# A change to a kernel

A Trainium2 kernel in Tile for eight cores. Each change is traced through the code before it is run; then its result is given, and at the end why.

## The inputs

From the reference program:

~~~python
kernel_name = 'mk_seq_postln_d1_jaxref_r4_9d5e8f'
~~~

The reference program's inputs, by name, type and shape, before any split over the cores:

~~~text
L0_attn_hidden_states: bfloat16 [1, 2048, 512]
L0_attn_Wq: bfloat16 [512, 2048]
L0_attn_bq: bfloat16 [2048]
L0_attn_Wcmp: bfloat16 [512, 1]
L0_attn_bcmp: bfloat16 [1]
L0_attn_Wk: bfloat16 [512, 128]
L0_attn_bk: bfloat16 [128]
L0_attn_Wv: bfloat16 [512, 128]
L0_attn_bv: bfloat16 [128]
L0_attn_Wlk: bfloat16 [512, 2048]
L0_attn_blk: bfloat16 [2048]
L0_attn_Wlv: bfloat16 [512, 2048]
L0_attn_blv: bfloat16 [2048]
L0_attn_qn_w: bfloat16 [128]
L0_attn_kn_w: bfloat16 [128]
L0_attn_Wo: bfloat16 [2048, 512]
L0_attn_bo: bfloat16 [512]
L0_ffn_gate_w: bfloat16 [16, 512]
L0_ffn_expert_bias: bfloat16 [16]
L0_ffn_w1: bfloat16 [16, 512, 352]
L0_ffn_w2: bfloat16 [16, 352, 512]
L0_ffn_w3: bfloat16 [16, 512, 352]
L0_ffn_sw1: bfloat16 [512, 704]
L0_ffn_sw2: bfloat16 [704, 512]
L0_ffn_sw3: bfloat16 [512, 704]
~~~

## The kernel

This version passes the check below.

~~~python
from concourse import mybir
import concourse.bass as bass
import numpy as np
import ml_dtypes
A = mybir.AluOpType
ACT = mybir.ActivationFunctionType
X = mybir.AxisListType.X
BF = mybir.dt.bfloat16
F = mybir.dt.float32
ALL = ("core_a", "core_b", "hbm")
RG = [list(range(8))]
NEG = -1e30
NT = 16
NA = 14
def input_shard_spec():
    col = (None, ALL)
    return {
        "L0_attn_Wq": col,
        "L0_attn_Wlk": col,
        "L0_attn_Wlv": col,
        "L0_attn_bq": (ALL,),
        "L0_attn_blk": (ALL,),
        "L0_attn_blv": (ALL,),
    }
def _tables():
    half = 32
    inv = 1.0 / 10000.0 ** (np.arange(half, dtype=np.float32) * np.float32(2.0 / 64))
    inv = inv.astype(np.float32)
    def cs(pos):
        ang = pos.astype(np.float32)[..., None] * inv
        c, s = np.cos(ang), np.sin(ang)
        cc = np.concatenate([c, c], -1)
        ss = np.concatenate([-s, s], -1)
        return cc, ss
    p = np.arange(128)[:, None]
    cc, ss = cs(np.arange(NT)[None, :] * 128 + p)
    ce, se = cs((np.arange(4)[None, :] * 128 + p + 1) * 4 - 1)
    return cc, ss, ce, se
def kernel(tc, ins, outs):
    nc = tc.nc
    out = outs[0][:]
    bf = ml_dtypes.bfloat16
    g = {k[3:]: v[:] for k, v in ins.items()}
    x = g["attn_hidden_states"][0]
    def inline(a, name):
        return nc.inline_tensor(np.ascontiguousarray(a), name=name)
    ccn, ssn, cen, sen = _tables()
    q_ = np.arange(128)[:, None]
    k_ = np.arange(128)[None, :]
    mprev = np.where(k_ >= q_, 0.0, NEG)
    mcur = np.where(k_ <= q_, 0.0, NEG)
    cmask = np.where(np.arange(32)[None, :] * 4 + 3 <= q_, 0.0, NEG)
    bmask = (q_ // 4 == np.arange(32)[None, :]).astype(np.float32)
    e0 = np.zeros((128, 128)); e0[0] = 1.0
    ident = np.eye(128)
    cb = np.concatenate([ident, 0.5 * ident, e0, mprev, mcur, cmask, bmask], 1).astype(bf)
    cb_d = inline(cb, "cb")
    tabd = inline(np.stack([ccn, ssn], 2).astype(np.float32), "tab")
    tabed = inline(np.stack([cen, sen], 2).astype(np.float32), "tabe")
    idf_d = inline(np.eye(128, dtype=np.float32), "idf")
    pid = nc.sync.partition_id()
    tt, ts = nc.vector.tensor_tensor, nc.vector.tensor_scalar
    def collective(o, i, **kw):
        with tc.collective(replica_groups=RG, shared_outs=[o], sems=1) as cc:
            (r,) = cc.sems
            n = cc.remote_dma_broadcast_einops(o, i, remote_sem=r, **kw)
            cc.wait_inc(r, n, acquire=[o])
    with (
        tc.sbuf_pool(name="keep", bufs=1) as K,
        tc.sbuf_pool(name="kwk", bufs=2) as KW,
        tc.tile_pool(name="dr", bufs=1, space=bass.MemoryType.DRAM) as DR,
        tc.psum_pool(name="ps", bufs=1) as PS,
    ):
        def pR(shape, dt=F):
            return PS.tile(shape, dt, tag="R", bufs=3, name="pR")
        def pS(shape, dt=F):
            return PS.tile(shape, dt, tag="S", bufs=2, name="pS")
        def pQ(shape, dt=F):
            return PS.tile(shape, dt, tag="Q", bufs=2, name="pQ")
        def pL(shape, dt=F):
            return PS.tile(shape, dt, tag="L", bufs=1, name="pL")
        cbt = K.tile([128, cb.shape[1]], BF, name="cbt")
        ide, idh, e0t = cbt[:, 0:128], cbt[:, 128:256], cbt[:, 256:384]
        mloc, cmk, bmk = cbt[:, 384:640], cbt[:, 640:672], cbt[:, 672:704]
        idf = K.tile([128, 128], F, name="idf")
        mhalf = K.tile([128, 8], F, name="mhalf")
        wo = K.tile([128, 16, 512], BF, name="wo")
        w1a = K.tile([128, 4, 2816], BF, name="w1a")
        w3a = K.tile([128, 4, 2816], BF, name="w3a")
        w2a = K.tile([128, NA, 512], BF, name="w2a")
        s1 = K.tile([128, 4, 704], BF, name="s1")
        s3 = K.tile([128, 4, 704], BF, name="s3")
        s2 = K.tile([128, 6, 512], BF, name="s2")
        rctx = [K.tile([128, 8, 256], BF, name=f"rctx{r}") for r in range(2)]
        xres = K.tile([128, 2, 512], BF, name="xres")
        bot = K.tile([128, 512], BF, name="bot")
        gw = K.tile([16, 512], BF, name="gw")
        gwT = K.tile([128, 4, 16], F, name="gwT")
        eb = K.tile([128, 16], BF, name="eb")
        x1, x1T, cwb = [], [], []
        def post_tiles(P, r):
            x1.append(P.tile([128, 512], F, name=f"x1_{r}"))
            x1T.append(P.tile([128, 4, 128], BF, name=f"x1T{r}"))
            cwb.append(P.tile([128, 16, 128], BF, name=f"cwb{r}"))
        post_tiles(K, 0)
        cwd = [DR.tile([16, 128], BF, name=f"cwd{r}") for r in range(2)]
        w2v = g["ffn_w2"].rearrange("e h d -> (e h) d").rearrange("(k p) d -> p k d", p=128)
        def layernorm(o, s):
            st6 = KW.tile([128, 6], F, tag="st6", name="st6")
            mv = KW.tile([128, 2], F, tag="mv", name="mv")
            rs = KW.tile([128, 1], F, tag="rs", name="rs")
            nc.vector.bn_stats(out=st6[:], in_=s)
            nc.vector.bn_aggr(out=mv[:], in_=st6[:])
            ts(out=rs[:], in0=mv[:, 1:2], scalar1=1e-5, scalar2=None, op0=A.add)
            nc.gpsimd.tensor_tensor(out=rs[:], in0=rs[:], in1=mhalf[:, 0:1], op=A.pow)
            ts(out=o, in0=s, scalar1=mv[:, 0:1], scalar2=rs[:], op0=A.subtract, op1=A.mult)
        def post(r):
            p = pR([128, 512]) if r else pQ([128, 512])
            for R_ in range(8):
                for h in range(2):
                    nc.tensor.matmul(p[:], lhsT=rctx[r][:, R_, 128 * h:128 * h + 128], rhs=wo[:, 2 * R_ + h], start=(R_ == 0 and h == 0), stop=False)
                if R_ % 2:
                    yield
            nc.tensor.matmul(p[:], lhsT=e0t, rhs=bot[:], start=False, stop=True)
            sres = KW.tile([128, 512], F, tag="sres", bufs=1, name="sres")
            tt(out=sres[:], in0=p[:], in1=xres[:, r], op=A.add)
            layernorm(x1[r][:], sres[:])
            yield
            pt = pR([128, 4, 128])
            for k in range(4):
                nc.tensor.transpose(pt[:, k], x1[r][:, 128 * k:128 * k + 128], idf[:])
            x1Tf = KW.tile([128, 4, 128], F, tag="x1Tf", bufs=1, name="x1Tf")
            nc.scalar.copy(out=x1T[r][:], in_=pt[:])
            nc.vector.tensor_copy(out=x1Tf[:], in_=pt[:])
            yield
            pg = pR([128, 16])
            for k in range(4):
                nc.tensor.matmul(pg[:], lhsT=x1Tf[:, k], rhs=gwT[:, k], start=(k == 0), stop=(k == 3))
            sc = KW.tile([128, 16], F, tag="sc", name="sc")
            ts(out=sc[:], in0=pg[:], scalar1=-80.0, scalar2=-1.0, op0=A.max, op1=A.mult)
            nc.scalar.activation(out=sc[:], in_=sc[:], func=ACT.Exp)
            ts(out=sc[:], in0=sc[:], scalar1=1.0, scalar2=None, op0=A.add)
            nc.vector.reciprocal(out=sc[:], in_=sc[:])
            sb = KW.tile([128, 16], F, tag="sb", name="sb")
            tt(out=sb[:], in0=sc[:], in1=eb[:], op=A.add)
            gp = KW.tile([128, 8], F, tag="gp", name="gp")
            nc.vector.memset(gp[:], NEG)
            nc.vector.reduce_max(out=gp[:, 0:4], in_=sb[:].rearrange("p (a b) -> p a b", b=4), axis=X)
            t8 = KW.tile([128, 8], F, tag="t8", name="t8")
            nc.vector.max(out=t8[:], in_=gp[:])
            gm = KW.tile([128, 4], F, tag="gm", name="gm")
            ts(out=gm[:], in0=gp[:, 0:4], scalar1=t8[:, 1:2], scalar2=None, op0=A.is_ge)
            ts(out=gm[:], in0=gm[:], scalar1=1e30, scalar2=NEG, op0=A.mult, op1=A.add)
            sb4 = sb[:].rearrange("p (a b) -> p a b", b=4)
            tt(out=sb4, in0=sb4, in1=gm[:].unsqueeze(2).to_broadcast([128, 4, 4]), op=A.add)
            t82 = KW.tile([128, 8], F, tag="t82", name="t82")
            nc.vector.max(out=t82[:], in_=sb[:])
            den = KW.tile([128, 1], F, tag="den", name="den")
            cw = KW.tile([128, 16], F, tag="cw", name="cw")
            nc.vector.scalar_tensor_tensor(out=cw[:], in0=sb[:], scalar=t82[:, 3:4], in1=sc[:], op0=A.is_ge, op1=A.mult, accum_out=den[:])
            nc.vector.reciprocal(out=den[:], in_=den[:])
            ts(out=cw[:], in0=cw[:], scalar1=den[:], scalar2=None, op0=A.mult)
            yield
            pcw = pR([16, 128])
            nc.tensor.transpose(pcw[:], cw[:], idf[:])
            cwT = KW.tile([16, 128], BF, tag="cwT", name="cwT")
            nc.vector.tensor_copy(out=cwT[:], in_=pcw[:])
            nc.sync.dma_start(out=cwd[r][:], in_=cwT[:])
            nc.sync.dma_start(out=cwb[r][:], in_=cwd[r][:].partition_broadcast(128))
        with (
            tc.sbuf_pool(name="att", bufs=1) as T,
            tc.sbuf_pool(name="wk", bufs=2) as W,
        ):
            wqkv = T.tile([128, 4, 768], BF, name="wqkv")
            wkv = T.tile([128, 4, 256], BF, name="wkv")
            wc = T.tile([128, 4, 1], BF, name="wc")
            brow = T.tile([128, 768 + 256], BF, name="brow")
            wn = T.tile([128, 2, 128], BF, name="wn")
            wn2 = T.tile([128, 2, 2, 64], F, name="wn2")
            ckT = T.tile([128, 512], BF, name="ckT")
            cv = T.tile([128, 4, 128], BF, name="cv")
            ctxT = [T.tile([128, 8, 256], BF, name=f"ctxT{r}") for r in range(2)]
            psp_bufs = [T.tile([128, 2, 512], BF, name=f"psp{i}") for i in range(2)]
            xv = x.rearrange("(t p) d -> p t d", p=128)
            xn, tabs, ft = [None] * 4, [None] * 4, [None] * NT
            def load_chunk(c):
                s4 = slice(4 * c, 4 * c + 4)
                xn[c] = W.tile([128, 4, 512], BF, tag="xn", bufs=2, name="xn")
                nc.sync.dma_start(out=xn[c][:], in_=xv[:, s4])
            def load_tab(c):
                tabs[c] = W.tile([128, 4, 2, 64], F, tag="tab", bufs=2, name="tab")
                nc.sync.dma_start(out=tabs[c][:], in_=tabd[:][:, 4 * c:4 * c + 4])
            nc.vector.memset(mhalf[:], -0.5)
            nc.gpsimd.memset(brow[:], 0.0)
            nc.scalar.dma_start(out=cbt[:], in_=cb_d[:])
            load_chunk(0)
            nc.scalar.dma_start(out=wc[:], in_=g["attn_Wcmp"].rearrange("(k p) o -> p k o", p=128))
            nc.scalar.dma_start(out=idf[:], in_=idf_d[:])
            for i, (n, w) in enumerate((("bq", "Wq"), ("blk", "Wlk"), ("blv", "Wlv"))):
                nc.sync.dma_start(out=wqkv[:, :, 256 * i:256 * i + 256], in_=g["attn_" + w].rearrange("(k p) d -> p k d", p=128))
            nc.scalar.dma_start(out=wn[:, 0], in_=g["attn_qn_w"].partition_broadcast(128))
            nc.scalar.dma_start(out=wn[:, 1], in_=g["attn_kn_w"].partition_broadcast(128))
            for i, n in enumerate(("bq", "blk", "blv")):
                nc.scalar.dma_start(out=brow[0:1, 256 * i:256 * i + 256], in_=g["attn_" + n].unsqueeze(0))
            load_tab(0)
            for i, n in enumerate(("k", "v")):
                nc.sync.dma_start(out=wkv[:, :, 128 * i:128 * i + 128], in_=g["attn_W" + n].rearrange("(k p) d -> p k d", p=128))
            for i, n in enumerate(("k", "v")):
                nc.sync.dma_start(out=brow[0:1, 768 + 128 * i:768 + 128 * i + 128], in_=g["attn_b" + n].unsqueeze(0))
            tabe = T.tile([128, 4, 2, 64], F, name="tabe")
            nc.sync.dma_start(out=tabe[:], in_=tabed[:])
            load_chunk(1)
            load_tab(1)
            nc.gpsimd.memset(bot[:], 0.0)
            for i in range(2):
                nc.gpsimd.tensor_copy(out=wn2[:, i, 0], in_=wn[:, i, 0:64])
                nc.gpsimd.tensor_copy(out=wn2[:, i, 1, 0:32], in_=wn[:, i, 32:64])
                nc.gpsimd.tensor_copy(out=wn2[:, i, 1, 32:64], in_=wn[:, i, 0:32])
            def fold(t):
                c, tl = t // 4, t % 4
                ft[t] = W.tile([128, 2, 2, 64], F, tag="ft", bufs=3, name="ft")
                nc.gpsimd.tensor_tensor(out=ft[t][:], in0=tabs[c][:, tl].unsqueeze(1).to_broadcast([128, 2, 2, 64]), in1=wn2[:], op=A.mult)
            xT = [None] * 4
            def load_late(i):
                if i == 0:
                    nc.sync.dma_start(out=bot[0:1, :], in_=g["attn_bo"].unsqueeze(0))
                    nc.sync.dma_start(out=eb[:], in_=g["ffn_expert_bias"].partition_broadcast(128))
                    nc.sync.dma_start(out=gw[:], in_=g["ffn_gate_w"])
                    nc.sync.dma_start(out=wo[:], in_=g["attn_Wo"].rearrange("(k p) d -> p k d", p=128))
                    nc.sync.dma_start(out=xres[:, 0], in_=x[bass.ds(pid * 128, 128), :])
                    nc.sync.dma_start(out=xres[:, 1], in_=x[bass.ds(pid * 128 + 1024, 128), :])
                elif i == 1:
                    nc.sync.dma_start(out=s1[:], in_=g["ffn_sw1"].rearrange("(k p) h -> p k h", p=128))
                    nc.sync.dma_start(out=s3[:], in_=g["ffn_sw3"].rearrange("(k p) h -> p k h", p=128))
                    nc.sync.dma_start(out=s2[:, 0:5], in_=g["ffn_sw2"][0:640].rearrange("(k p) d -> p k d", p=128))
                    nc.sync.dma_start(out=s2[0:64, 5], in_=g["ffn_sw2"][640:704])
                    for e in range(8):
                        for d, s in ((w1a, "ffn_w1"), (w3a, "ffn_w3")):
                            nc.sync.dma_start(out=d[:, :, 352 * e:352 * e + 352], in_=g[s][e].rearrange("(k p) h -> p k h", p=128))
                    nc.sync.dma_start(out=w2a[:], in_=w2v[:, 0:NA])
            def chunk(c):
                xT[c] = W.tile([128, 4, 512], BF, tag="xT", bufs=2, name="xT")
                for t2 in range(2):
                    p = pR([128, 4, 256], BF)
                    for i in range(2):
                        for k in range(4):
                            nc.tensor.transpose(p[:, k, 128 * i:128 * i + 128], xn[c][:, 2 * t2 + i, 128 * k:128 * k + 128], ide)
                    if t2 == 0 or c == 0:
                        nc.vector.tensor_copy(out=xT[c][:, :, 256 * t2:256 * t2 + 256], in_=p[:])
                    else:
                        nc.scalar.copy(out=xT[c][:, :, 256:512], in_=p[:])
                    if t2 == 0:
                        yield
            def compress(c):
                pl = pR([128, 4])
                for t in range(4):
                    for k in range(4):
                        nc.tensor.matmul(pl[:, t:t + 1], lhsT=xT[c][:, k, 128 * t:128 * t + 128], rhs=wc[:, k, :], start=(k == 0), stop=(k == 3))
                L = W.tile([128, 4], F, tag="L", name="L")
                nc.vector.tensor_copy(out=L[:], in_=pl[:])
                yield
                yield
                plt = pR([4, 128])
                nc.tensor.transpose(plt[:], L[:], idf[:])
                LT = W.tile([4, 32, 4], F, tag="LT", name="LT")
                mg = W.tile([4, 32], F, tag="mg", name="mg")
                v = plt[:].rearrange("p (a b) -> p a b", b=4)
                nc.vector.reduce_max(out=mg[:], in_=v, axis=X)
                tt(out=LT[:], in0=v, in1=mg[:].unsqueeze(2).to_broadcast([4, 32, 4]), op=A.subtract)
                nc.scalar.activation(out=LT[:], in_=LT[:], func=ACT.Exp)
                yield
                nc.vector.reduce_sum(out=mg[:], in_=LT[:], axis=X)
                nc.vector.reciprocal(out=mg[:], in_=mg[:])
                tt(out=LT[:], in0=LT[:], in1=mg[:].unsqueeze(2).to_broadcast([4, 32, 4]), op=A.mult)
                yield
                pw = pR([128, 4])
                nc.tensor.transpose(pw[:], LT[:].rearrange("p a b -> p (a b)"), idf[0:4, 0:4])
                wt = W.tile([128, 4], F, tag="wt", name="wt")
                nc.vector.tensor_copy(out=wt[:], in_=pw[:])
                Ws = W.tile([128, 4, 32], BF, tag="Ws", name="Ws")
                tt(out=Ws[:], in0=bmk.unsqueeze(1).to_broadcast([128, 4, 32]), in1=wt[:].unsqueeze(2).to_broadcast([128, 4, 32]), op=A.mult)
                yield
                yield
                pe = pR([128, 4, 128])
                for k in range(4):
                    for t in range(4):
                        nc.tensor.matmul(pe[:, k, 32 * t:32 * t + 32], lhsT=xn[c][:, t, 128 * k:128 * k + 128], rhs=Ws[:, t, :], start=True, stop=True)
                ET = W.tile([128, 4, 128], BF, tag="ET", name="ET")
                nc.scalar.copy(out=ET[:], in_=pe[:])
                yield
                yield
                p = pR([128, 256])
                for k in range(4):
                    nc.tensor.matmul(p[:], lhsT=ET[:, k], rhs=wkv[:, k, :], start=(k == 0), stop=False)
                nc.tensor.matmul(p[:], lhsT=e0t, rhs=brow[:, 768:1024], start=False, stop=True)
                sE = W.tile([128, 1], F, tag="sE", name="sE")
                j = W.tile([128, 128], BF, tag="junk", name="junk")
                nc.scalar.activation(out=j[:], in_=p[:, 0:128], func=ACT.Square, accum_out=sE[:])
                AE = W.tile([128, 64], F, tag="AE", name="AE")
                BE = W.tile([128, 64], F, tag="BE", name="BE")
                AEb = W.tile([128, 128], BF, tag="AEb", name="AEb")
                if c == 0:
                    tt(out=tabe[:], in0=tabe[:], in1=wn2[:, 1].unsqueeze(1).to_broadcast([128, 4, 2, 64]), op=A.mult)
                tt(out=AE[:], in0=p[:, 0:64], in1=tabe[:, c, 0], op=A.mult)
                tt(out=BE[:, 0:32], in0=p[:, 32:64], in1=tabe[:, c, 1, 0:32], op=A.mult)
                tt(out=BE[:, 32:64], in0=p[:, 0:32], in1=tabe[:, c, 1, 32:64], op=A.mult)
                tt(out=AEb[:, 0:64], in0=AE[:], in1=BE[:], op=A.add)
                tt(out=AEb[:, 64:128], in0=p[:, 64:128], in1=wn[:, 1, 64:128], op=A.mult)
                nc.scalar.copy(out=cv[:, c], in_=p[:, 128:256])
                nc.gpsimd.tensor_scalar(out=sE[:], in0=sE[:], scalar1=1.0 / 128, scalar2=1e-6, op0=A.mult, op1=A.add)
                nc.gpsimd.tensor_tensor(out=sE[:], in0=sE[:], in1=mhalf[:, 0:1], op=A.pow)
                dgE = W.tile([128, 128], BF, tag="dgE", name="dgE")
                nc.gpsimd.tensor_tensor(out=dgE[:], in0=ide, in1=sE[:].to_broadcast([128, 128]), op=A.mult)
                yield
                yield
                p2 = pR([128, 128])
                nc.tensor.matmul(p2[:], lhsT=AEb[:], rhs=dgE[:], start=True, stop=True)
                nc.scalar.copy(out=ckT[:, 128 * c:128 * c + 128], in_=p2[:])
            def gate_t():
                p = pR([128, 4, 16], BF)
                for k in range(4):
                    nc.tensor.transpose(p[:, k], gw[:, 128 * k:128 * k + 128], cbt[0:16, 0:16])
                nc.vector.tensor_copy(out=gwT[:], in_=p[:])
                yield
            qk = [None] * NT
            vv = [None] * NT
            st_ = {}
            def prepA(t):
                c, tl = t // 4, t % 4
                tk = slice(128 * tl, 128 * tl + 128)
                pq = pQ([128, 4, 128])
                for k in range(4):
                    nc.tensor.matmul(pq[:], lhsT=xT[c][:, k, tk], rhs=wqkv[:, k, 0:512], start=(k == 0), stop=False)
                nc.tensor.matmul(pq[:], lhsT=e0t, rhs=brow[:, 0:512], start=False, stop=True)
                pv = pL([128, 2, 128])
                for k in range(4):
                    nc.tensor.matmul(pv[:], lhsT=xT[c][:, k, tk], rhs=wqkv[:, k, 512:768], start=(k == 0), stop=False)
                nc.tensor.matmul(pv[:], lhsT=e0t, rhs=brow[:, 512:768], start=False, stop=True)
                st_["A", t] = (pq, pv)
            def square(t):
                pq, pv = st_["A", t]
                ss = W.tile([128, 4], F, tag="ss", bufs=2, name="ss")
                for i in range(4):
                    j = W.tile([128, 128], BF, tag="junk", name="junk")
                    nc.scalar.activation(out=j[:], in_=pq[:, i], func=ACT.Square, accum_out=ss[:, i:i + 1])
                vv[t] = W.tile([128, 2, 128], BF, tag="vv", bufs=7, name="vv")
                nc.scalar.copy(out=vv[t][:], in_=pv[:])
                st_["Q", t] = ss
            def rinv(t):
                ss = st_.pop(("Q", t))
                ts(out=ss[:, 0:2], in0=ss[:, 0:2], scalar1=128e-6, scalar2=None, op0=A.add)
                ts(out=ss[:, 2:4], in0=ss[:, 2:4], scalar1=1.0 / 128, scalar2=1e-6, op0=A.mult, op1=A.add)
                rr = W.tile([128, 4], F, tag="rr", name="rr")
                nc.gpsimd.tensor_tensor(out=rr[:], in0=ss[:], in1=mhalf[:, 0:4], op=A.pow)
                dg = W.tile([128, 4, 128], BF, tag="dg", bufs=3, name="dg")
                nc.gpsimd.tensor_tensor(out=dg[:], in0=ide.unsqueeze(1).to_broadcast([128, 4, 128]), in1=rr[:].unsqueeze(2).to_broadcast([128, 4, 128]), op=A.mult)
                st_["D", t] = dg
            def rope(t):
                pq, _ = st_.pop(("A", t))
                Aq = W.tile([128, 4, 64], F, tag="Aq", name="Aq")
                Bq = W.tile([128, 4, 64], F, tag="Bq", name="Bq")
                Ab = W.tile([128, 4, 128], BF, tag="Ab", bufs=3, name="Ab")
                P4 = pq[:].rearrange("p (a b) d -> p a b d", a=2)
                Cs, Ss = ft[t][:, :, 0], ft[t][:, :, 1]
                B4 = Bq[:].rearrange("p (a b) d -> p a b d", a=2)
                A4 = Aq[:].rearrange("p (a b) d -> p a b d", a=2)
                Ab4 = Ab[:].rearrange("p (a b) d -> p a b d", a=2)
                tt(out=A4, in0=P4[:, :, :, 0:64], in1=Cs.unsqueeze(2).to_broadcast([128, 2, 2, 64]), op=A.mult)
                tt(out=B4[:, :, :, 0:32], in0=P4[:, :, :, 32:64], in1=Ss[:, :, 0:32].unsqueeze(2).to_broadcast([128, 2, 2, 32]), op=A.mult)
                tt(out=B4[:, :, :, 32:64], in0=P4[:, :, :, 0:32], in1=Ss[:, :, 32:64].unsqueeze(2).to_broadcast([128, 2, 2, 32]), op=A.mult)
                tt(out=Ab4[:, :, :, 64:128], in0=P4[:, :, :, 64:128], in1=wn[:, :, 64:128].unsqueeze(2).to_broadcast([128, 2, 2, 64]), op=A.mult)
                nc.gpsimd.tensor_tensor(out=Ab[:, :, 0:64], in0=Aq[:], in1=Bq[:], op=A.add)
                st_["B", t] = Ab
            def prepB(t):
                Ab, dg = st_.pop(("B", t)), st_.pop(("D", t))
                pt = pR([128, 4, 128])
                for i in range(4):
                    nc.tensor.matmul(pt[:, i], lhsT=Ab[:, i], rhs=dg[:, i], start=True, stop=True)
                qk[t] = W.tile([128, 4, 128], BF, tag="qk", bufs=4, name="qk")
                nc.scalar.copy(out=qk[t][:], in_=pt[:])
            def score(t):
                Wd = 32 * (t + 1)
                lo = 0 if t > 0 else 1
                st = W.tile([128, 4], F, tag="st", bufs=3, name="st")
                psl = pL([128, 2, 256])
                for h in range(2):
                    nc.tensor.matmul(psl[:, h, 128 * lo:256], lhsT=ide, rhs=mloc[:, 128 * lo:256], start=True, stop=False)
                    if t > 0:
                        nc.tensor.matmul(psl[:, h, 0:128], lhsT=qk[t][:, h], rhs=qk[t - 1][:, 2 + h], start=False, stop=False)
                    nc.tensor.matmul(psl[:, h, 128:256], lhsT=qk[t][:, h], rhs=qk[t][:, 2 + h], start=False, stop=True)
                nml = W.tile([128, 2], F, tag="nml", name="nml")
                nc.vector.reduce_max(out=nml[:], in_=psl[:, :, 128 * lo:256], axis=X, negate=True)
                if Wd <= 256:
                    ps_ = pS([128, 2, 256])
                    pss = [ps_[:, h, 0:Wd] for h in range(2)]
                else:
                    pss = [pS([128, 512])[:, 0:Wd] for h in range(2)]
                for h in range(2):
                    nc.tensor.matmul(pss[h], lhsT=qk[t][:, h], rhs=ckT[:, 0:Wd], start=True, stop=False)
                    nc.tensor.matmul(pss[h][:, Wd - 32:Wd], lhsT=ide, rhs=cmk, start=False, stop=True)
                Pl = W.tile([128, 2, 256], BF, tag="Pl", name="Pl")
                for h in range(2):
                    nc.scalar.activation(out=Pl[:, h, 128 * lo:256], in_=psl[:, h, 128 * lo:256], func=ACT.Exp, bias=nml[:, h:h + 1], accum_out=st[:, h:h + 1])
                tv = W.tile([128, 2, 8], F, tag="tv", name="tv")
                nms = W.tile([128, 2], F, tag="nms", name="nms")
                for h in range(2):
                    nc.vector.max(out=tv[:, h], in_=pss[h])
                ts(out=nms[:], in0=tv[:, :, 0], scalar1=-1e29, scalar2=-1.0, op0=A.max, op1=A.mult)
                es = W.tile([128, 2, 512], BF, tag="es", name="es")
                st_["S", t] = (st, pss, tv, nms, es, Pl)
            def exps(t):
                st, pss, tv, nms, es, Pl = st_["S", t]
                Wd = 32 * (t + 1)
                for h in range(2):
                    nc.scalar.activation(out=es[:, h, 0:Wd], in_=pss[h], func=ACT.Exp, bias=nms[:, h:h + 1])
            def select(t):
                st, pss, tv, nms, es, Pl = st_.pop(("S", t))
                Wd = 32 * (t + 1)
                Ps = psp_bufs[t % 2]
                for h in range(2):
                    nc.vector.scalar_tensor_tensor(out=Ps[:, h, 0:Wd], in0=pss[h], scalar=tv[:, h, 7:8], in1=es[:, h, 0:Wd], op0=A.is_ge, op1=A.mult, accum_out=st[:, 2 + h:3 + h])
                ts(out=st[:], in0=st[:], scalar1=1e-9, scalar2=None, op0=A.max)
                rc = W.tile([128, 4], F, tag="rc", name="rc")
                nc.vector.reciprocal(out=rc[:], in_=st[:])
                dg = W.tile([128, 4, 128], BF, tag="dga", name="dga")
                nc.gpsimd.tensor_tensor(out=dg[:], in0=idh.unsqueeze(1).to_broadcast([128, 4, 128]), in1=rc[:].unsqueeze(2).to_broadcast([128, 4, 128]), op=A.mult)
                st_["P", t] = (Pl, Ps, dg)
            def trans(t):
                Pl, Ps, dg = st_.pop(("P", t))
                nb = (32 * (t + 1) + 127) // 128
                lo = 0 if t > 0 else 1
                ptl = pR([128, 2, 2, 128])
                for h in range(2):
                    for b in range(lo, 2):
                        nc.tensor.matmul(ptl[:, h, b], lhsT=Pl[:, h, 128 * b:128 * b + 128], rhs=dg[:, h], start=True, stop=True)
                if nb <= 2:
                    p_ = pR([128, 2, 2, 128])
                    pts = [p_[:, 0], p_[:, 1]]
                else:
                    p_ = None
                    pts = [pR([128, 4, 128]) for h in range(2)]
                for h in range(2):
                    for b in range(nb):
                        nc.tensor.matmul(pts[h][:, b], lhsT=Ps[:, h, 128 * b:128 * b + 128], rhs=dg[:, 2 + h], start=True, stop=True)
                st_["C", t] = (ptl, p_, pts)
            def tcopy(t):
                ptl, p_, pts = st_.pop(("C", t))
                nb = (32 * (t + 1) + 127) // 128
                lo = 0 if t > 0 else 1
                PTl = W.tile([128, 2, 2, 128], BF, tag="PTl", name="PTl")
                PTs = W.tile([128, 2, 4, 128], BF, tag="PTs", name="PTs")
                nc.scalar.copy(out=PTl[:, :, lo:2], in_=ptl[:, :, lo:2])
                if nb <= 2:
                    nc.vector.tensor_copy(out=PTs[:, :, 0:nb], in_=p_[:, :, 0:nb])
                else:
                    nc.vector.tensor_copy(out=PTs[:, 0, 0:nb], in_=pts[0][:, 0:nb])
                    nc.scalar.copy(out=PTs[:, 1, 0:nb], in_=pts[1][:, 0:nb])
                st_["T", t] = (PTl, PTs)
            def pv_(t):
                PTl, PTs = st_.pop(("T", t))
                nb = (32 * (t + 1) + 127) // 128
                lo = 0 if t > 0 else 1
                pc = pR([128, 2, 128])
                for h in range(2):
                    ops = [(vv[t - 1 + b][:, h], PTl[:, h, b]) for b in range(lo, 2)]
                    ops += [(cv[:, b], PTs[:, h, b]) for b in range(nb)]
                    for i, (l, r) in enumerate(ops):
                        nc.tensor.matmul(pc[:, h], lhsT=l, rhs=r, start=(i == 0), stop=(i == len(ops) - 1))
                nc.scalar.copy(out=ctxT[t // 8][:, t % 8], in_=pc[:].rearrange("p a b -> p (a b)"))
            starts = {9: [gate_t], 11: [lambda: post(0)]}
            for c in range(1, 4):
                starts.setdefault(4 * c - 7, []).append(lambda c=c: compress(c))
            active = []
            com0 = compress(0)
            def side():
                for a_ in list(active):
                    if next(a_, StopIteration) is StopIteration:
                        active.remove(a_)
            def ok(t):
                return 0 <= t < NT
            with tc.manual_schedule(engines={mybir.EngineType.PE, mybir.EngineType.Activation, mybir.EngineType.DVE, mybir.EngineType.Pool}):
                for _ in chunk(0):
                    pass
                for _ in range(4):
                    next(com0)
                chs = [None, chunk(1), chunk(2), chunk(3)]
                for s in range(-4, NT + 1):
                    active += [f() for f in starts.get(s, [])]
                    if s in (0, 4):
                        load_tab(s // 4 + 2)
                    if s in (0, 3):
                        load_late(s // 3)
                    if s in (-2, 2):
                        load_chunk(s // 4 + 3)
                    if s == -4:
                        for b in psp_bufs:
                            nc.gpsimd.memset(b[:], 0.0)
                    if s == 9:
                        collective(rctx[0][:], ctxT[0][:], rearrange="R P S F -> S P R F")
                    if ok(s + 3):
                        rinv(s + 3)
                    if ok(s - 1):
                        tcopy(s - 1)
                    if ok(s + 1):
                        score(s + 1)
                    side()
                    if ok(s + 2):
                        prepB(s + 2)
                    if s > 11:
                        side()
                    if ok(s + 1):
                        exps(s + 1)
                    if ok(s + 3):
                        rope(s + 3)
                    if ok(s + 4):
                        fold(s + 4)
                        prepA(s + 4)
                        square(s + 4)
                    if s < -1:
                        for _ in range(3):
                            next(com0, None)
                    for c in range(1, 4):
                        if s in (max(4 * c - 9, -4), 4 * c - 8):
                            next(chs[c], None)
                            if s == -4:
                                next(chs[c], None)
                    if ok(s - 1):
                        pv_(s - 1)
                    if ok(s + 1):
                        select(s + 1)
                    if ok(s):
                        trans(s)
                    if s < 11:
                        side()
                while active:
                    side()
                collective(rctx[1][:], ctxT[1][:], rearrange="R P S F -> S P R F")
        with (
            tc.sbuf_pool(name="ffn", bufs=1) as T,
            tc.sbuf_pool(name="fwk", bufs=2) as W,
        ):
            post_tiles(T, 1)
            w2b = T.tile([128, 44 - NA, 512], BF, name="w2b")
            w1b = T.tile([128, 4, 2816], BF, name="w1b")
            w3b = T.tile([128, 4, 2816], BF, name="w3b")
            og = [wo[:, 8 * r:8 * r + 8, :] for r in range(2)]
            yo = [T.tile([128, 512], BF, name=f"yo{r}") for r in range(2)]
            def lw2(a, b):
                nc.sync.dma_start(out=w2b[:, a - NA:b - NA], in_=w2v[:, a:b])
            lw2(14, 18)
            lw2(18, 22)
            for e in range(8):
                for d, s in ((w1b, "ffn_w1"), (w3b, "ffn_w3")):
                    nc.sync.dma_start(out=d[:, :, 352 * e:352 * e + 352], in_=g[s][8 + e].rearrange("(k p) h -> p k h", p=128))
                if e % 2 == 0:
                    a = 22 + 11 * e // 4
                    b = 22 + 11 * (e + 2) // 4
                    lw2(a, b)
            tiles = [("s", j, 64 if j == 5 else 128) for j in range(6)] + [("e", j, 128) for j in range(44)]
            batches = [tiles[0:4], tiles[4:6]] + [tiles[6 + 4 * i:10 + 4 * i] for i in range(11)]
            def cw_regions(j0, n):
                res = []
                for j in range(j0, j0 + n):
                    a = 128 * j
                    while a < 128 * j + 128:
                        e = a // 352
                        b = min(352 * (e + 1), 128 * j + 128)
                        if a == 128 * j and b == a + 128 and res and res[-1][2] == e and res[-1][1] == (0, 128) and res[-1][0][1] == j - j0:
                            res[-1][0][1] += 1
                        else:
                            lo_, hi_ = a - 128 * j, b - 128 * j
                            for c0_, c1_ in ([(32, 64), (64, 128)] if lo_ == 32 else [(lo_, hi_)]):
                                res.append(([j - j0, j - j0 + 1], (c0_, c1_), e))
                        a = b
                return res
            def ffn(r, hook):
                py = pL([128, 512])
                pend = None
                def second(bt, hh, first, last):
                    for i, (kd, j, m) in enumerate(bt):
                        w = s2[0:m, j] if kd == "s" else (w2a[:, j] if j < NA else w2b[:, j - NA])
                        nc.tensor.matmul(py[:], lhsT=hh[0:m, i], rhs=w, start=(first and i == 0), stop=(last and i == len(bt) - 1))
                for bi, bt in enumerate(batches):
                    n = len(bt)
                    pa, pb = pS([128, 4, 128]), pQ([128, 4, 128])
                    for i, (kd, j, m) in enumerate(bt):
                        wa, wb, off = (s1, s3, 0) if kd == "s" else (w1a, w3a, 0) if j < 22 else (w1b, w3b, 22)
                        c0 = 128 * (j - off)
                        for w, pp in ((wa, pa), (wb, pb)):
                            for k in range(4):
                                nc.tensor.matmul(pp[0:m, i], lhsT=w[:, k, c0:c0 + m], rhs=x1T[r][:, k], start=(k == 0), stop=(k == 3))
                    sa = W.tile([128, 4, 128], BF, tag="sa", name="sa")
                    hh = W.tile([128, 4, 128], BF, tag="hh", bufs=3, name="hh")
                    regs = [(slice(0, 128), slice(0, n))] if bt[-1][2] == 128 else [(slice(0, 128), slice(0, n - 1)), (slice(0, 64), slice(n - 1, n))]
                    for a, b in regs:
                        nc.scalar.activation(out=sa[a, b], in_=pa[a, b], func=ACT.Silu)
                        tt(out=hh[a, b], in0=pb[a, b], in1=sa[a, b], op=A.mult)
                    if bt[0][0] == "e":
                        for (ta, tb), (pa_, pb_), e in cw_regions(bt[0][1], n):
                            v = hh[pa_:pb_, ta:tb]
                            tt(out=v, in0=v, in1=cwb[r][pa_:pb_, e].unsqueeze(1).to_broadcast([pb_ - pa_, tb - ta, 128]), op=A.mult)
                    if pend is not None:
                        second(*pend, first=(bi == 1), last=False)
                    pend = (bt, hh)
                    if hook is not None and bi >= 2:
                        next(hook, None)
                second(*pend, first=False, last=True)
                s = KW.tile([128, 512], F, tag="sres", bufs=1, name="sres")
                tt(out=s[:], in0=py[:], in1=x1[r][:], op=A.add)
                layernorm(yo[r][:], s[:])
            def store(r):
                collective(og[r], yo[r][:], repeat="R P F -> S P R F")
                nc.sync.dma_start(out=out[0, 1024 * r:1024 * r + 1024].rearrange("(c p) d -> p c d", p=128), in_=og[r])
            hook = post(1)
            ffn(0, hook)
            for _ in hook:
                pass
            store(0)
            ffn(1, None)
            store(1)
~~~

## The check

Each version is built for the chip and then run in the instruction-level simulator with its race detector on. The run must end, and the outputs must be finite and agree with the reference within bounds. A version can fail by a data race, a semaphore race, a deadlock, NaN or inf, wrong values, a read of memory that it has not written, or a refusal by the build. The simulator fills memory that was never written with NaN and refuses most reads of bytes that still belong to an earlier tile. Tile gives a tile its slot at its first write; tiles of one tag take their slots in the order in which the code first writes them, while other ready work may be reordered; a deadlock over slots is found when the kernel is built.

## Change 1, to the kernel above

~~~diff
--- before.py
+++ after.py
@@ -11,7 +11,7 @@
 RG = [list(range(8))]
 NEG = -1e30
 NT = 16
-NA = 14
+NA = 10
 def input_shard_spec():
     col = (None, ALL)
     return {
@@ -105,7 +105,7 @@
         post_tiles(K, 0)
         cwd = [DR.tile([16, 128], BF, name=f"cwd{r}") for r in range(2)]
         w2v = g["ffn_w2"].rearrange("e h d -> (e h) d").rearrange("(k p) d -> p k d", p=128)
-        def layernorm(o, s):
+        def ln_stats(s):
             st6 = KW.tile([128, 6], F, tag="st6", name="st6")
             mv = KW.tile([128, 2], F, tag="mv", name="mv")
             rs = KW.tile([128, 1], F, tag="rs", name="rs")
@@ -113,34 +113,38 @@
             nc.vector.bn_aggr(out=mv[:], in_=st6[:])
             ts(out=rs[:], in0=mv[:, 1:2], scalar1=1e-5, scalar2=None, op0=A.add)
             nc.gpsimd.tensor_tensor(out=rs[:], in0=rs[:], in1=mhalf[:, 0:1], op=A.pow)
+            return mv, rs
+        def ln_apply(o, s, mv, rs):
             ts(out=o, in0=s, scalar1=mv[:, 0:1], scalar2=rs[:], op0=A.subtract, op1=A.mult)
         def post(r):
-            p = pR([128, 512]) if r else pQ([128, 512])
+            pP = pR if r else pQ
+            p = pP([128, 512])
             for R_ in range(8):
                 for h in range(2):
                     nc.tensor.matmul(p[:], lhsT=rctx[r][:, R_, 128 * h:128 * h + 128], rhs=wo[:, 2 * R_ + h], start=(R_ == 0 and h == 0), stop=False)
-                if R_ % 2:
+                if R_ in (2, 5):
                     yield
             nc.tensor.matmul(p[:], lhsT=e0t, rhs=bot[:], start=False, stop=True)
             sres = KW.tile([128, 512], F, tag="sres", bufs=1, name="sres")
             tt(out=sres[:], in0=p[:], in1=xres[:, r], op=A.add)
-            layernorm(x1[r][:], sres[:])
+            mv, rs = ln_stats(sres[:])
             yield
-            pt = pR([128, 4, 128])
+            ln_apply(x1[r][:], sres[:], mv, rs)
+            yield
+            pt = pP([128, 4, 128])
             for k in range(4):
                 nc.tensor.transpose(pt[:, k], x1[r][:, 128 * k:128 * k + 128], idf[:])
             x1Tf = KW.tile([128, 4, 128], F, tag="x1Tf", bufs=1, name="x1Tf")
             nc.scalar.copy(out=x1T[r][:], in_=pt[:])
             nc.vector.tensor_copy(out=x1Tf[:], in_=pt[:])
             yield
-            pg = pR([128, 16])
+            pg = pP([128, 16])
             for k in range(4):
                 nc.tensor.matmul(pg[:], lhsT=x1Tf[:, k], rhs=gwT[:, k], start=(k == 0), stop=(k == 3))
             sc = KW.tile([128, 16], F, tag="sc", name="sc")
-            ts(out=sc[:], in0=pg[:], scalar1=-80.0, scalar2=-1.0, op0=A.max, op1=A.mult)
-            nc.scalar.activation(out=sc[:], in_=sc[:], func=ACT.Exp)
-            ts(out=sc[:], in0=sc[:], scalar1=1.0, scalar2=None, op0=A.add)
-            nc.vector.reciprocal(out=sc[:], in_=sc[:])
+            nc.scalar.activation(out=sc[:], in_=pg[:], func=ACT.Tanh, scale=0.5)
+            yield
+            ts(out=sc[:], in0=sc[:], scalar1=0.5, scalar2=0.5, op0=A.mult, op1=A.add)
             sb = KW.tile([128, 16], F, tag="sb", name="sb")
             tt(out=sb[:], in0=sc[:], in1=eb[:], op=A.add)
             gp = KW.tile([128, 8], F, tag="gp", name="gp")
@@ -161,12 +165,67 @@
             nc.vector.reciprocal(out=den[:], in_=den[:])
             ts(out=cw[:], in0=cw[:], scalar1=den[:], scalar2=None, op0=A.mult)
             yield
-            pcw = pR([16, 128])
+            pcw = pP([16, 128])
             nc.tensor.transpose(pcw[:], cw[:], idf[:])
             cwT = KW.tile([16, 128], BF, tag="cwT", name="cwT")
             nc.vector.tensor_copy(out=cwT[:], in_=pcw[:])
             nc.sync.dma_start(out=cwd[r][:], in_=cwT[:])
             nc.sync.dma_start(out=cwb[r][:], in_=cwd[r][:].partition_broadcast(128))
+        tiles = [("s", j, 64 if j == 5 else 128) for j in range(6)] + [("e", j, 128) for j in range(44)]
+        shared_b = [tiles[0:4], tiles[4:6]]
+        expert_b = [tiles[6 + 4 * i:10 + 4 * i] for i in range(11)]
+        late = {}
+        def cw_regions(j0, n):
+            res = []
+            for j in range(j0, j0 + n):
+                a = 128 * j
+                while a < 128 * j + 128:
+                    e = a // 352
+                    b = min(352 * (e + 1), 128 * j + 128)
+                    if a == 128 * j and b == a + 128 and res and res[-1][2] == e and res[-1][1] == (0, 128) and res[-1][0][1] == j - j0:
+                        res[-1][0][1] += 1
+                    else:
+                        lo_, hi_ = a - 128 * j, b - 128 * j
+                        for c0_, c1_ in ([(32, 64), (64, 128)] if lo_ == 32 else [(lo_, hi_)]):
+                            res.append(([j - j0, j - j0 + 1], (c0_, c1_), e))
+                    a = b
+            return res
+        def ffn(r, batches):
+            py = pL([128, 512])
+            pend = None
+            def second(bt, hh, first, last):
+                for i, (kd, j, m) in enumerate(bt):
+                    w = s2[0:m, j] if kd == "s" else (w2a[:, j] if j < NA else late["w2b"][:, j - NA])
+                    nc.tensor.matmul(py[:], lhsT=hh[0:m, i], rhs=w, start=(first and i == 0), stop=(last and i == len(bt) - 1))
+            for bi, bt in enumerate(batches):
+                n = len(bt)
+                pa, pb = pS([128, 4, 128]), pQ([128, 4, 128])
+                for i, (kd, j, m) in enumerate(bt):
+                    wa, wb, off = (s1, s3, 0) if kd == "s" else (w1a, w3a, 0) if j < 22 else (late["w1b"], late["w3b"], 22)
+                    c0 = 128 * (j - off)
+                    for w, pp in ((wa, pa), (wb, pb)):
+                        for k in range(4):
+                            nc.tensor.matmul(pp[0:m, i], lhsT=w[:, k, c0:c0 + m], rhs=x1T[r][:, k], start=(k == 0), stop=(k == 3))
+                sa = KW.tile([128, 4, 128], BF, tag="sa", name="sa")
+                hh = KW.tile([128, 4, 128], BF, tag="hh", bufs=3, name="hh")
+                regs = [(slice(0, 128), slice(0, n))] if bt[-1][2] == 128 else [(slice(0, 128), slice(0, n - 1)), (slice(0, 64), slice(n - 1, n))]
+                for a, b in regs:
+                    nc.scalar.activation(out=sa[a, b], in_=pa[a, b], func=ACT.Silu)
+                    tt(out=hh[a, b], in0=pb[a, b], in1=sa[a, b], op=A.mult)
+                if bt[0][0] == "e":
+                    for (ta, tb), (pa_, pb_), e in cw_regions(bt[0][1], n):
+                        v = hh[pa_:pb_, ta:tb]
+                        tt(out=v, in0=v, in1=cwb[r][pa_:pb_, e].unsqueeze(1).to_broadcast([pb_ - pa_, tb - ta, 128]), op=A.mult)
+                if pend is not None:
+                    second(*pend, first=(bi == 1), last=False)
+                pend = (bt, hh)
+                yield
+            second(*pend, first=False, last=True)
+            s = KW.tile([128, 512], F, tag="sres", bufs=1, name="sres")
+            tt(out=s[:], in0=py[:], in1=x1[r][:], op=A.add)
+            mv, rs = ln_stats(s[:])
+            for i in range(2):
+                ln_apply(late["yo"][r][:, i], s[:, 256 * i:256 * i + 256], mv, rs)
         with (
             tc.sbuf_pool(name="att", bufs=1) as T,
             tc.sbuf_pool(name="wk", bufs=2) as W,
@@ -194,10 +253,10 @@
             nc.gpsimd.memset(brow[:], 0.0)
             nc.scalar.dma_start(out=cbt[:], in_=cb_d[:])
             load_chunk(0)
+            for i, w, q in ((0, "Wq", nc.sync), (1, "Wlk", nc.scalar), (2, "Wlv", nc.sync)):
+                q.dma_start(out=wqkv[:, :, 256 * i:256 * i + 256], in_=g["attn_" + w].rearrange("(k p) d -> p k d", p=128))
             nc.scalar.dma_start(out=wc[:], in_=g["attn_Wcmp"].rearrange("(k p) o -> p k o", p=128))
             nc.scalar.dma_start(out=idf[:], in_=idf_d[:])
-            for i, (n, w) in enumerate((("bq", "Wq"), ("blk", "Wlk"), ("blv", "Wlv"))):
-                nc.sync.dma_start(out=wqkv[:, :, 256 * i:256 * i + 256], in_=g["attn_" + w].rearrange("(k p) d -> p k d", p=128))
             nc.scalar.dma_start(out=wn[:, 0], in_=g["attn_qn_w"].partition_broadcast(128))
             nc.scalar.dma_start(out=wn[:, 1], in_=g["attn_kn_w"].partition_broadcast(128))
             for i, n in enumerate(("bq", "blk", "blv")):
@@ -467,9 +526,15 @@
                     for i, (l, r) in enumerate(ops):
                         nc.tensor.matmul(pc[:, h], lhsT=l, rhs=r, start=(i == 0), stop=(i == len(ops) - 1))
                 nc.scalar.copy(out=ctxT[t // 8][:, t % 8], in_=pc[:].rearrange("p a b -> p (a b)"))
-            starts = {9: [gate_t], 11: [lambda: post(0)]}
-            for c in range(1, 4):
+            starts = {8: [gate_t]}
+            po0 = post(0)
+            f0 = ffn(0, shared_b + expert_b)
+            calls = {(11, 1): [po0], (12, 0): [po0], (12, 1): [po0], (13, 0): [po0], (13, 1): [po0], (14, 0): [po0], (14, 1): [po0], (15, 0): [f0], (15, 1): [po0, f0], (16, 1): [f0]}
+            for c in range(2, 4):
                 starts.setdefault(4 * c - 7, []).append(lambda c=c: compress(c))
+            com1 = compress(1)
+            for k, n_ in (((0, 0), 2), ((0, 1), 1), ((1, 0), 2), ((1, 1), 2), ((2, 0), 2), ((2, 1), 2)):
+                calls[k] = [com1] * n_
             active = []
             com0 = compress(0)
             def side():
@@ -506,8 +571,8 @@
                     side()
                     if ok(s + 2):
                         prepB(s + 2)
-                    if s > 11:
-                        side()
+                    for g_ in calls.get((s, 0), ()):
+                        next(g_, None)
                     if ok(s + 1):
                         exps(s + 1)
                     if ok(s + 3):
@@ -520,35 +585,33 @@
                         for _ in range(3):
                             next(com0, None)
                     for c in range(1, 4):
-                        if s in (max(4 * c - 9, -4), 4 * c - 8):
+                        if s in ((-2, -1) if c == 1 else (4 * c - 9, 4 * c - 8)):
                             next(chs[c], None)
-                            if s == -4:
-                                next(chs[c], None)
                     if ok(s - 1):
                         pv_(s - 1)
                     if ok(s + 1):
                         select(s + 1)
                     if ok(s):
                         trans(s)
-                    if s < 11:
-                        side()
+                    side()
+                    for g_ in calls.get((s, 1), ()):
+                        next(g_, None)
                 while active:
                     side()
                 collective(rctx[1][:], ctxT[1][:], rearrange="R P S F -> S P R F")
         with (
             tc.sbuf_pool(name="ffn", bufs=1) as T,
-            tc.sbuf_pool(name="fwk", bufs=2) as W,
         ):
             post_tiles(T, 1)
             w2b = T.tile([128, 44 - NA, 512], BF, name="w2b")
             w1b = T.tile([128, 4, 2816], BF, name="w1b")
             w3b = T.tile([128, 4, 2816], BF, name="w3b")
-            og = [wo[:, 8 * r:8 * r + 8, :] for r in range(2)]
-            yo = [T.tile([128, 512], BF, name=f"yo{r}") for r in range(2)]
+            og = [wo[:, 8 * r:8 * r + 8, :].rearrange("p (h c) (b d) -> p h (c b) d", h=2, b=2) for r in range(2)]
+            yo = [T.tile([128, 2, 256], BF, name=f"yo{r}") for r in range(2)]
             def lw2(a, b):
                 nc.sync.dma_start(out=w2b[:, a - NA:b - NA], in_=w2v[:, a:b])
-            lw2(14, 18)
-            lw2(18, 22)
+            lw2(10, 16)
+            lw2(16, 22)
             for e in range(8):
                 for d, s in ((w1b, "ffn_w1"), (w3b, "ffn_w3")):
                     nc.sync.dma_start(out=d[:, :, 352 * e:352 * e + 352], in_=g[s][8 + e].rearrange("(k p) h -> p k h", p=128))
@@ -556,65 +619,22 @@
                     a = 22 + 11 * e // 4
                     b = 22 + 11 * (e + 2) // 4
                     lw2(a, b)
-            tiles = [("s", j, 64 if j == 5 else 128) for j in range(6)] + [("e", j, 128) for j in range(44)]
-            batches = [tiles[0:4], tiles[4:6]] + [tiles[6 + 4 * i:10 + 4 * i] for i in range(11)]
-            def cw_regions(j0, n):
-                res = []
-                for j in range(j0, j0 + n):
-                    a = 128 * j
-                    while a < 128 * j + 128:
-                        e = a // 352
-                        b = min(352 * (e + 1), 128 * j + 128)
-                        if a == 128 * j and b == a + 128 and res and res[-1][2] == e and res[-1][1] == (0, 128) and res[-1][0][1] == j - j0:
-                            res[-1][0][1] += 1
-                        else:
-                            lo_, hi_ = a - 128 * j, b - 128 * j
-                            for c0_, c1_ in ([(32, 64), (64, 128)] if lo_ == 32 else [(lo_, hi_)]):
-                                res.append(([j - j0, j - j0 + 1], (c0_, c1_), e))
-                        a = b
-                return res
-            def ffn(r, hook):
-                py = pL([128, 512])
-                pend = None
-                def second(bt, hh, first, last):
-                    for i, (kd, j, m) in enumerate(bt):
-                        w = s2[0:m, j] if kd == "s" else (w2a[:, j] if j < NA else w2b[:, j - NA])
-                        nc.tensor.matmul(py[:], lhsT=hh[0:m, i], rhs=w, start=(first and i == 0), stop=(last and i == len(bt) - 1))
-                for bi, bt in enumerate(batches):
-                    n = len(bt)
-                    pa, pb = pS([128, 4, 128]), pQ([128, 4, 128])
-                    for i, (kd, j, m) in enumerate(bt):
-                        wa, wb, off = (s1, s3, 0) if kd == "s" else (w1a, w3a, 0) if j < 22 else (w1b, w3b, 22)
-                        c0 = 128 * (j - off)
-                        for w, pp in ((wa, pa), (wb, pb)):
-                            for k in range(4):
-                                nc.tensor.matmul(pp[0:m, i], lhsT=w[:, k, c0:c0 + m], rhs=x1T[r][:, k], start=(k == 0), stop=(k == 3))
-                    sa = W.tile([128, 4, 128], BF, tag="sa", name="sa")
-                    hh = W.tile([128, 4, 128], BF, tag="hh", bufs=3, name="hh")
-                    regs = [(slice(0, 128), slice(0, n))] if bt[-1][2] == 128 else [(slice(0, 128), slice(0, n - 1)), (slice(0, 64), slice(n - 1, n))]
-                    for a, b in regs:
-                        nc.scalar.activation(out=sa[a, b], in_=pa[a, b], func=ACT.Silu)
-                        tt(out=hh[a, b], in0=pb[a, b], in1=sa[a, b], op=A.mult)
-                    if bt[0][0] == "e":
-                        for (ta, tb), (pa_, pb_), e in cw_regions(bt[0][1], n):
-                            v = hh[pa_:pb_, ta:tb]
-                            tt(out=v, in0=v, in1=cwb[r][pa_:pb_, e].unsqueeze(1).to_broadcast([pb_ - pa_, tb - ta, 128]), op=A.mult)
-                    if pend is not None:
-                        second(*pend, first=(bi == 1), last=False)
-                    pend = (bt, hh)
-                    if hook is not None and bi >= 2:
-                        next(hook, None)
-                second(*pend, first=False, last=True)
-                s = KW.tile([128, 512], F, tag="sres", bufs=1, name="sres")
-                tt(out=s[:], in0=py[:], in1=x1[r][:], op=A.add)
-                layernorm(yo[r][:], s[:])
+            late.update(w1b=w1b, w3b=w3b, w2b=w2b, yo=yo)
             def store(r):
-                collective(og[r], yo[r][:], repeat="R P F -> S P R F")
-                nc.sync.dma_start(out=out[0, 1024 * r:1024 * r + 1024].rearrange("(c p) d -> p c d", p=128), in_=og[r])
+                o2 = [og[r][:, i] for i in range(2)]
+                with tc.collective(replica_groups=RG, shared_outs=o2, sems=2) as cc:
+                    for i in range(2):
+                        n = cc.remote_dma_broadcast_einops(o2[i], yo[r][:, i], remote_sem=cc.sems[i], repeat="R P F -> S P R F")
+                        cc.wait_inc(cc.sems[i], n, acquire=[o2[i]])
+                for i in range(2):
+                    nc.sync.dma_start(out=out[0, 1024 * r:1024 * r + 1024, 256 * i:256 * i + 256].rearrange("(c p) d -> p c d", p=128), in_=o2[i])
             hook = post(1)
-            ffn(0, hook)
+            for i, _ in enumerate(f0):
+                if i >= 2:
+                    next(hook, None)
             for _ in hook:
                 pass
             store(0)
-            ffn(1, None)
+            for _ in ffn(1, expert_b + shared_b):
+                pass
             store(1)
~~~

### Trace

**1. Hunks.**
- `NA` 14→10: `w2a` loses 4 rows, `w2b` gains 4.
- `layernorm` becomes `ln_stats` plus `ln_apply`.
- `post`: PSUM tag Q for r=0, R for r=1; new yield points; sigmoid through Tanh.
- `ffn`, `cw_regions` and the batch lists move up. `ffn` becomes a generator, `sa`/`hh` come from `KW`, and `late` holds later tiles.
- `wqkv` loads use two queues.
- `calls` replaces `starts[11]`; `compress(1)` runs from `calls`; `gate_t` moves to s=8.
- `chunk(1)` moves to s=-2,-1; `side()` now always runs at the end of a trip.
- `yo`/`og` are split in halves, `store` uses two semaphores, and `ffn(1)` runs the experts first.

**2. SBUF in the attention phase, in bytes.** `sa` 2·1024 and `hh` 3·1024 now live beside the attention pools. With each tile rounded up to 32 B:
- `K`: 1408+512+32+16384+2·22528+10240+2·5632+6144+8192+2048+1024+1024+256+32+2048+1024+4096 = 110784.
- `KW`: small tiles 1408, `sres` and `x1Tf` 4096, `sa`/`hh` 5120 = 10624.
- `att`: 6144+2048+32+2048+512+1024+1024+1024+8192+4096+2048 = 28192.
- `wk`: xn 8192, tab 4096, ft 3072, xT 8192, vv 3584, dg 3072, Aq and Bq 4096, Ab 3072, qk 4096, Pl 2048, es 4096, dga 2048, PTl 2048, PTs 4096, ET 2048, LT 1024, Ws 512, five tiles of 512, and 992 of small ones = 62944.

The total is 212544. The Trainium skill's SBUF page gives 224 KiB less 16 KiB of descriptor scratch, which is 212992. That leaves a few hundred bytes; one more `w2a` row would not fit, which explains 10.

The FFN phase is 121408 plus 2048+1024+4096+34816+45056+2048 = 210496. Both fit.

**3. w2 rows.** `w2a` holds 0..9. `lw2(10, 16)` and `lw2(16, 22)` fill `w2b` 0..11, then 22→27→33→38→44 fill 12..33. Every j is written before its read under index `j - NA`.

**4. `chunk(1)` and slot turnover.** Does xT[1] still arrive in time? Its halves are written at s=-2 and s=-1, and `prepA(4)` reads it at s=0. `chunk(2)` first writes at s=-1 into xT[0]'s slot, after `prepA(3)` in the same trip. `chunk(3)` starts at s=3, after `prepA(7)`. For xn, `load_chunk(3)` at s=2 needs `compress(1)` past `pe`. Its seventh `next` does that: two at (0,0), one at (0,1), two at (1,0), two at (1,1). So the last reader is written in trip 1.

**5. Is ckT[128:256] ready?** `compress(1)` has ten yields and so needs eleven `next` calls; 2+1+2+2+2+2 = 11. The `p2` copy falls at (2,1). `score(4)`, with Wd=160, runs at s=3. `compress(2)` ends mid s=6, before `score(8)` at s=7, and `compress(3)` mid s=10, before `score(12)` at s=11.

**6. Tag R under a fixed engine order.** `trans(t)` holds two R tiles for t≤7 and all three for t≥8, until `tcopy` in the next trip. An R allocation at the end of a trip s≥8, with its evacuation queued ahead of `tcopy` on both ACT and DVE, would deadlock.
- `compress(3)` starts at s=5, so its end-of-trip calls are nexts 2, 4, 6, 8 and 10. Next 4 does SBUF work only and the others do nothing.
- `gate_t` uses R in the mid call of s=8, after `tcopy(7)`; its end call only finishes.
- `com1` at (0,1), (1,1) and (2,1) uses `plt`, `pe` and `p2` one at a time while two R tiles are held. Each is read within the same `next`, so the third slot suffices.
- `post(0)` calls at the end of trips 11 to 15 would hit the full tag, but `pP = pR if r else pQ` gives them Q.

No cycle over R remains.

**7. Tags Q, S and L.** At (11,1), Q holds pq(15), released by `rope(15)` at s=12, and `p`, held until the add at (12,1). `prepA` has ended, so no third Q is asked for. `pt`, `pg`, `pcw` and the FFN's `pb` are each written and read within one call.

S: the two tiles of `score(15)` are read out by `select(15)` at s=14, and `f0` first takes S at (15,0).

L: the last `psl` is read at s=14. `py` is first written by `second` at (15,1) and keeps the single slot until `f0` ends; `ffn(1)` takes its own `py` after that.

**8. The `post(0)` sequence.**
- (11,1) R_ 0..2; (12,0) 3..5; (12,1) the rest and statistics.
- (13,0) `ln_apply`; (13,1) transposes writing `x1T[0]`.
- (14,0) gate and Tanh; (14,1) selection; (15,1) `pcw` and the DMAs to `cwb[0]`.

`f0` reads `x1T[0]` at (15,0). Its first expert batch, the first to read `cwb[0]`, is at (16,1), after the DMA in code order, so Tile orders the pair. `calls[(15, 1)]` lists `po0` before `f0`. That batch has j 0..3 on `w1a`, and no `late` key is touched before `late.update`.

**9. Rest of the FFN.** Thirteen batches, three done in attention, leave ten yields; i=2..9 gives `hook` eight calls, exactly the 7 yields plus the end of `post(1)`. Its `sres` is released by its `ln_apply` before `f0` writes its own. In `ffn(1)`, the last batch is tiles 4 and 5 with m=64, and `hh[0:64, 1]` is all that is read of the second. `first` is set at bi==1, `stop` on the last matmul.

**10. Arithmetic.** 0.5·tanh(x/2)+0.5 equals the sigmoid. ScalarE may read PSUM. Tanh's table budget is 4 ULP by the Trainium skill, against 400 for Exp. The dropped clamp guarded the exponential; Tanh saturates, so no inf arises.

**11. `store`.** `og[r]` reads (h c)=8 rows with h=2, c=4, and b=2, d=256; c steps 512 and b 256, so (c b) merges to eight blocks of 256. The halves are wo rows 8r..8r+3 and 8r+4..8r+7, disjoint. Could one half's arrivals satisfy the other's wait? Each broadcast names `cc.sems[i]` and each wait uses the same one with its own `n`. Both outputs stand in `shared_outs`, and both are acquired before the output DMAs. Columns 256·i match `yo[r][:, i]`. The collective's entry protocol is not printed.

**12. Weighing.** No fault is established. The riskiest changes are the margin of a few hundred bytes and the new late accesses under full R; the latter closes with `pP = pR if r else pQ`. The split collective is consistent in the printed lines. The forecast is that the version passes.

Verdict before the run: it passes the check (chance of passing: 82 in 100).

### Result

The version passed the check.

## Why change 1 passed

A near version deadlocked:

~~~text
concourse.bass_interp.DeadlockException: Deadlock detected!
Tile pR_2237 (needed by I-2238, InstMatmult from kernel.py::135) is waiting for a slot of tag 'R' of pool 'ps' (bufs=3); all of that tag's slots are held by pR_2222, pR_2227, pR_2228.
If the tiles on a line above must be live at the same time, raise bufs= for their tag or give some of them another tag.
Core 0, ins I-2239, InstMatmult from kernel.py::135 deadlocked waiting for instruction I-2238, InstMatmult from kernel.py::135 to start in instruction I-2239
Core 0, ins I-2240, InstMatmult from kernel.py::135 deadlocked waiting for instruction I-2239, InstMatmult from kernel.py::135 to start in instruction I-2240
[cut]
~~~

From that version to this one:

~~~diff
--- before.py
+++ after.py
@@ -118,5 +118,6 @@
             ts(out=o, in0=s, scalar1=mv[:, 0:1], scalar2=rs[:], op0=A.subtract, op1=A.mult)
         def post(r):
-            p = pR([128, 512]) if r else pQ([128, 512])
+            pP = pR if r else pQ
+            p = pP([128, 512])
             for R_ in range(8):
                 for h in range(2):
@@ -131,5 +132,5 @@
             ln_apply(x1[r][:], sres[:], mv, rs)
             yield
-            pt = pR([128, 4, 128])
+            pt = pP([128, 4, 128])
             for k in range(4):
                 nc.tensor.transpose(pt[:, k], x1[r][:, 128 * k:128 * k + 128], idf[:])
@@ -138,5 +139,5 @@
             nc.vector.tensor_copy(out=x1Tf[:], in_=pt[:])
             yield
-            pg = pR([128, 16])
+            pg = pP([128, 16])
             for k in range(4):
                 nc.tensor.matmul(pg[:], lhsT=x1Tf[:, k], rhs=gwT[:, k], start=(k == 0), stop=(k == 3))
@@ -165,5 +166,5 @@
             ts(out=cw[:], in0=cw[:], scalar1=den[:], scalar2=None, op0=A.mult)
             yield
-            pcw = pR([16, 128])
+            pcw = pP([16, 128])
             nc.tensor.transpose(pcw[:], cw[:], idf[:])
             cwT = KW.tile([16, 128], BF, tag="cwT", name="cwT")
~~~

The rule comes from the code and the message: engine order is fixed by `tc.manual_schedule`, and tag R has `bufs=3`. For t≥8, `trans(t)` takes all three slots (`ptl` and two `pts`), which `tcopy(t)` empties only in the next trip.

The easiest break was `post(0)` at (13,1). In the near version, `pt = pR([128, 4, 128])` comes after `trans(13)`. Its ACT copy to `x1T[0]` and DVE copy to `x1Tf` are issued ahead of `tcopy(13)` on those queues. The transposes wait for an R slot, the copies wait for the transposes, and `tcopy(13)` waits behind the copies.

The message fits: `pR_2237` wants a slot while `pR_2222`, `pR_2227` and `pR_2228` hold all three. By the hunk headers kernel.py::135 is the `pt` transpose, and the numbers fit `trans(13)` just before it: `ptl` 2222, four matmuls, the two `pts` 2227 and 2228, eight matmuls, then `pt` 2237 and its first transpose I-2238.

Now `pP = pR if r else pQ` and `pt = pP([128, 4, 128])` put r=0 on Q, where `rope(15)` released the last `pq` at s=12 and `p` was read at (12,1). `pcw` at (15,1), behind `trans(15)`, would close a like cycle (not run on its own): its one copy is on DVE, and the ACT copies of `tcopy(15)` would stand behind the Silu of `f0`, whose matmuls queue behind the `pcw` transpose on PE; `pg` at (14,0) comes after `tcopy(13)` and was safe on R.

On a chip. No chip run of this version is shown, and a pass in the simulator leaves that open.

The trace in hindsight. The forecast was right. Step 6 decided it: it names the three held R slots, the evacuation queued ahead of `tcopy`, and `pP` as the escape; step 7 shows that Q has room. One claim in step 6 is too wide: "`post(0)` calls at the end of trips 11 to 15 would hit the full tag". The calls at (12,1) and (14,1) allocate no PSUM tile, and `p` at (11,1) was on Q already in the near version, so only `pt` at (13,1) and `pcw` at (15,1) met it. The SBUF sums recount to 212544 and 210496 bytes. Step 11 left the collective's entry protocol open as unprinted; the pass settles that doubt for the simulator only.

To carry over. When a generator's steps are moved to new points of a manually scheduled loop, count at each point the slots of every PSUM tag it allocates. Check whether its evacuation is issued ahead of the copy that frees them.
